# A change to a kernel

A Trainium2 kernel in Tile for eight cores. Each change is traced through the code before it is run; then its result is given, and at the end why.

## The inputs

From the reference program:

~~~python
kernel_name = 'mk_xattn_ffn_d1_seqx_r2_80f759'
_drawn_inputs = setup_float32
def setup_float32(seed: int=0):
    np.random.seed(seed)
    _w = jnp.asarray
    def _rec_inputs():
        import jax
        import jax.numpy as jnp
        _rk = jax.random.key(0)
        x = -0.000125 + 0.9999 * jax.random.normal(jax.random.fold_in(_rk, 1), (8, 100, 512), jnp.float32)
        _lenS = 100 - jax.random.randint(jax.random.fold_in(_rk, 7), (8,), 0, max(1, 100 // 4) + 1, jnp.int32)
        _lenS2 = 722 - jax.random.randint(jax.random.fold_in(_rk, 8), (8,), 0, max(1, 722 // 4) + 1, jnp.int32)
        _ctx_1024P = jax.random.normal(jax.random.fold_in(_rk, 11), (8, 16, 512), jnp.float32)
        _ctx_1024c = jax.random.dirichlet(jax.random.fold_in(_rk, 511), 0.3 * jnp.ones((16,), jnp.float32), (8, 722))
        _ctx_1024t = jnp.einsum('bsk,bkd->bsd', _ctx_1024c, _ctx_1024P)
        _ctx_1024t = _ctx_1024t * jax.lax.rsqrt(jnp.mean(jnp.square(_ctx_1024t)) + 1e-12) * 0.953939
        ctx_1024 = -1.78809e-06 + 0.0312453 * (_ctx_1024t + 0.3 * jax.random.normal(jax.random.fold_in(_rk, 611), (8, 722, 512), jnp.float32))
        return (x, ctx_1024)
    x, ctx_1024 = _rec_inputs()
    def _L0_xattn_setup():
        import jax, jax.numpy as jnp
        import numpy as np
        E, T, H, F = (16, 1024, 512, 2048)
        key = jax.random.key(0)
        kx, k1, k2, k3 = jax.random.split(key, 4)
        s = 1.0 / np.sqrt(H)
        return {'x': jax.random.normal(kx, (E, T, H), dtype=jnp.float32), 'w1': jax.random.normal(k1, (E, F, H), dtype=jnp.float32) * s, 'v1': jax.random.normal(k2, (E, F, H), dtype=jnp.float32) * s, 'w2': jax.random.normal(k3, (E, F, H), dtype=jnp.float32) * s}
    _L0_xattn_all = _L0_xattn_setup()
    _L0_xattn_in = {k: v for k, v in _L0_xattn_all.items() if k in ()}
    del _L0_xattn_all
    def _L0_ffn_setup():
        import jax, jax.numpy as jnp
        import numpy as np
        B, S, D, F, E = (2, 1024, 512, 1024, 16)
        key = jax.random.key(0)
        k = jax.random.split(key, 4)
        scale1 = float(np.sqrt(2.0 / D))
        scale2 = float(np.sqrt(2.0 / F))
        return {'h': jax.random.normal(k[0], (B, S, D), dtype=jnp.float32), 'router_w': jax.random.normal(k[1], (D, E), dtype=jnp.float32) * (1.0 / np.sqrt(D)), 'w1': jax.random.normal(k[2], (E, D, F), dtype=jnp.float32) * scale1, 'b1': jnp.zeros((E, F), dtype=jnp.float32), 'w2': jax.random.normal(k[3], (E, F, D), dtype=jnp.float32) * scale2, 'b2': jnp.zeros((E, D), dtype=jnp.float32)}
    _L0_ffn_all = _L0_ffn_setup()
    _L0_ffn_in = {k: v for k, v in _L0_ffn_all.items() if k in ('router_w', 'w1', 'b1', 'w2', 'b2')}
    del _L0_ffn_all
    return {'x': x, 'ctx_1024': ctx_1024, 'L0_ffn_router_w': _L0_ffn_in['router_w'], 'L0_ffn_w1': _L0_ffn_in['w1'], 'L0_ffn_b1': _L0_ffn_in['b1'], 'L0_ffn_w2': _L0_ffn_in['w2'], 'L0_ffn_b2': _L0_ffn_in['b2']}
def setup_float32(seed=0):
    import zlib
    import numpy as np
    out = dict(_drawn_inputs(seed))
    spreads = {'L0_ffn_b1': (0.0, 0.416), 'L0_ffn_b2': (0.0, 0.407)}
    factors = {}
    for name, (base, spread) in spreads.items():
        noise = np.random.default_rng([zlib.crc32(name.encode()), seed]).standard_normal(out[name].shape)
        drawn = base * np.exp(spread * noise) if base else spread * noise
        out[name] = jnp.asarray(drawn.astype(out[name].dtype))
    for name, factor in factors.items():
        out[name] = (out[name] * factor).astype(out[name].dtype)
    return out
def setup_inputs():
    return {k: jnp.asarray(v).astype(jnp.bfloat16) for k, v in setup_float32(0).items()}
~~~

## The kernel

This version passes the check below.

~~~python
import concourse.bass as bass
from concourse import mybir
BF = mybir.dt.bfloat16
F32 = mybir.dt.float32
U32 = mybir.dt.uint32
ACT = mybir.ActivationFunctionType
ALU = mybir.AluOpType
G = [list(range(8))]
MESH = ("core_a", "core_b", "hbm")
T, D, S, E, F = 100, 512, 722, 16, 1024
NB = 8
CAP = 256
def input_shard_spec():
    return {
        "x": (MESH, None, None),
        "ctx_1024": (MESH, None, None),
        "L0_ffn_w1": (MESH, None, None),
        "L0_ffn_b1": (MESH, None),
        "L0_ffn_w2": (MESH, None, None),
    }
def kernel(tc, ins, outs):
    nc = tc.nc
    x, ctx = ins["x"], ins["ctx_1024"]
    rw, w1, b1 = ins["L0_ffn_router_w"], ins["L0_ffn_w1"], ins["L0_ffn_b1"]
    w2, b2 = ins["L0_ffn_w2"], ins["L0_ffn_b2"]
    out = outs[0]
    SB = [min(128, S - 128 * j) for j in range(6)]
    with tc.sbuf_pool(name="sb", bufs=1) as pool, tc.psum_pool(name="ps", bufs=1) as psp:
        def sb(shape, dt, name):
            return pool.tile(shape, dt, name=name)
        def ps(shape, dt, name, tag):
            return psp.tile(shape, dt, name=name, tag=tag)
        x_sb = sb([T, D], BF, "x_sb")
        nc.sync.dma_start(out=x_sb[:], in_=x[0])
        ctx_sb = sb([128, 6, D], BF, "ctx_sb")
        cf = ctx[0]
        nc.sync.dma_start(out=ctx_sb[:, 0:2, :], in_=cf[0:256].rearrange("(q p) d -> p q d", p=128))
        nc.sync.dma_start(out=ctx_sb[:, 2:5, :], in_=cf[256:640].rearrange("(q p) d -> p q d", p=128))
        nc.sync.dma_start(out=ctx_sb[0:82, 5, :], in_=cf[640:722])
        rw_sb = sb([128, 4, E], BF, "rw_sb")
        nc.scalar.dma_start(out=rw_sb[:], in_=rw[:, :].rearrange("(k p) e -> p k e", p=128))
        b2_sb = sb([E, D], BF, "b2_sb")
        nc.scalar.dma_start(out=b2_sb[:], in_=b2[:, :])
        b1_sb = sb([1, 2, F], BF, "b1_sb")
        nc.scalar.dma_start(out=b1_sb[:], in_=b1[:, :].rearrange("(o e) f -> o e f", o=1))
        w1_sb = sb([128, 2, 4, F], BF, "w1_sb")
        w2_sb = sb([128, 2, 8, D], BF, "w2_sb")
        for e in range(2):
            nc.sync.dma_start(out=w1_sb[:, e], in_=w1[e].rearrange("(k p) f -> p k f", p=128))
        for e in range(2):
            nc.sync.dma_start(out=w2_sb[:, e], in_=w2[e].rearrange("(k p) f -> p k f", p=128))
        ones = sb([128, 128], BF, "ones")
        nc.vector.memset(ones[:], 1.0)
        onesr = sb([1, CAP], BF, "onesr")
        nc.vector.memset(onesr[:], 1.0)
        ident = sb([128, 128], BF, "ident")
        nc.gpsimd.affine_select(out=ident[:], in_=ones[:], pattern=[[-1, 128]], compare_op=ALU.is_equal,
                                fill=0.0, base=0, channel_multiplier=1)
        tri = sb([T, T], BF, "tri")
        nc.gpsimd.affine_select(out=tri[:], in_=ones[:T, :T], pattern=[[1, T]], compare_op=ALU.is_gt,
                                fill=0.0, base=0, channel_multiplier=-1)
        iota1 = sb([T, CAP], F32, "iota1")
        iota_i = sb([T, CAP], mybir.dt.int32, "iota_i")
        nc.gpsimd.iota(iota_i[:], pattern=[[1, CAP]], base=1, channel_multiplier=0)
        nc.gpsimd.tensor_copy(iota1[:], iota_i[:])
        iotab = sb([T, CAP], BF, "iotab")
        nc.gpsimd.tensor_copy(iotab[:], iota1[:])
        mhalf = sb([T, 1], F32, "mhalf")
        nc.vector.memset(mhalf[:], -0.5)
        iota0 = sb([T, E], F32, "iota0")
        nc.vector.tensor_scalar(out=iota0[:], in0=iota1[:, 0:E], scalar1=1.0, scalar2=None, op0=ALU.subtract)
        def ln_stats(src, name):
            st = sb([T, 6], F32, name + "_st")
            nc.vector.bn_stats(out=st[:], in_=src)
            mv = sb([T, 2], F32, name + "_mv")
            nc.vector.bn_aggr(out=mv[:], in_=st[:])
            ve = sb([T, 1], F32, name + "_ve")
            nc.vector.tensor_scalar(out=ve[:], in0=mv[:, 1:2], scalar1=1e-5, scalar2=None, op0=ALU.add)
            rstd = sb([T, 1], F32, name + "_rstd")
            nc.gpsimd.tensor_tensor(out=rstd[:], in0=ve[:], in1=mhalf[:], op=ALU.pow)
            return mv, rstd
        mv1, rstd1 = ln_stats(x_sb[:], "l1")
        xn32 = sb([T, D], F32, "xn32")
        nc.vector.tensor_scalar(out=xn32[:], in0=x_sb[:], scalar1=mv1[:, 0:1], scalar2=rstd1[:],
                                op0=ALU.subtract, op1=ALU.mult)
        xhl = sb([T, 2, D], BF, "xhl")
        nc.vector.tensor_copy(xhl[:, 0], xn32[:])
        nc.vector.tensor_tensor(out=xhl[:, 1], in0=xn32[:], in1=xhl[:, 0], op=ALU.subtract)
        xT_ps = ps([128, 4, T], BF, "xT_ps", "a")
        for k in range(4):
            nc.tensor.transpose(xT_ps[:, k], x_sb[:, k * 128:(k + 1) * 128], ident[:T, :T])
        xT = sb([128, 4, T], BF, "xT")
        nc.scalar.copy(xT[:], xT_ps[:])
        xhT_ps = ps([128, 2, 4, T], BF, "xhT_ps", "b")
        for i in range(2):
            for k in range(4):
                nc.tensor.transpose(xhT_ps[:, i, k], xhl[:, i, k * 128:(k + 1) * 128], ident[:T, :T])
        xhT = sb([128, 2, 4, T], BF, "xhT")
        nc.vector.tensor_copy(xhT[:], xhT_ps[:])
        x1_ps = [ps([128, 3, T], F32, f"x1_ps{i}", f"x1{i}") for i in range(2)]
        cw_ps = ps([128, 6, E], F32, "cw_ps", "cw")
        ctxT = sb([128, 6, 4, 128], BF, "ctxT")
        for j in range(6):
            n = SB[j]
            tp = ps([128, 4, 128], BF, "tp", "ab"[j % 2])
            for k in range(4):
                nc.tensor.transpose(tp[:, k, :n], ctx_sb[:n, j, k * 128:(k + 1) * 128], ident[:n, :n])
            if j % 2 == 0:
                nc.vector.tensor_copy(ctxT[:, j, :, :n], tp[:, :, :n])
            else:
                nc.scalar.copy(ctxT[:, j, :, :n], tp[:, :, :n])
            for i in range(2):
                for k in range(4):
                    nc.tensor.matmul(x1_ps[j // 3][:n, j % 3], lhsT=ctxT[:, j, k, :n], rhs=xhT[:, i, k],
                                     start=(i == 0 and k == 0), stop=(i == 1 and k == 3))
            for k in range(4):
                nc.tensor.matmul(cw_ps[:n, j], lhsT=ctxT[:, j, k, :n], rhs=rw_sb[:, k], start=(k == 0), stop=(k == 3))
        chl = sb([128, 6, 2, E], BF, "chl")
        for q, n in ((slice(0, 5), 128), (slice(5, 6), 82)):
            nc.vector.tensor_copy(chl[:n, q, 0], cw_ps[:n, q])
            nc.vector.tensor_tensor(out=chl[:n, q, 1], in0=cw_ps[:n, q], in1=chl[:n, q, 0], op=ALU.subtract)
        g32 = sb([128, 6, T], F32, "g32")
        h = sb([128, 6, T], BF, "h")
        for i, q, p, n in ((0, slice(0, 3), slice(0, 3), 128), (1, slice(3, 5), slice(0, 2), 128), (1, slice(5, 6), slice(2, 3), 82)):
            nc.scalar.activation(out=g32[:n, q], in_=x1_ps[i][:n, p], func=ACT.Gelu_apprx_tanh)
            nc.vector.tensor_tensor(out=h[:n, q], in0=x1_ps[i][:n, p], in1=g32[:n, q], op=ALU.mult)
        cs_ps = ps([T, E], F32, "cs_ps", "a")
        for k in range(4):
            nc.tensor.matmul(cs_ps[:], lhsT=ones[:, :T], rhs=rw_sb[:, k], start=(k == 0), stop=(k == 3))
        cs = sb([T, E], F32, "cs")
        nc.vector.tensor_copy(cs[:], cs_ps[:])
        x2_ps = ps([T, D], F32, "x2_ps", "b")
        lg_ps = ps([T, E], F32, "lg_ps", "lg")
        nc.tensor.matmul(x2_ps[:], lhsT=ident[:T, :T], rhs=x_sb[:], start=True, stop=False)
        for k in range(4):
            nc.tensor.matmul(lg_ps[:], lhsT=xT[:, k], rhs=rw_sb[:, k], start=(k == 0), stop=False)
        for j in range(6):
            n = SB[j]
            nc.tensor.matmul(x2_ps[:], lhsT=h[:n, j], rhs=ctx_sb[:n, j], start=False, stop=(j == 5))
        for j in range(6):
            n = SB[j]
            for i in range(2):
                nc.tensor.matmul(lg_ps[:], lhsT=h[:n, j], rhs=chl[:n, j, i], start=False, stop=(j == 5 and i == 1))
        mv2, rstd2 = ln_stats(x2_ps[:], "l2")
        xn2 = sb([T, D], BF, "xn2")
        nc.vector.tensor_scalar(out=xn2[:], in0=x2_ps[:], scalar1=mv2[:, 0:1], scalar2=rstd2[:],
                                op0=ALU.subtract, op1=ALU.mult)
        xall = sb([T, NB, D], BF, "xall")
        with tc.collective(replica_groups=G, shared_outs=[xall[:]], sems=1, stream="x") as cc:
            (r,) = cc.sems
            inc = cc.remote_dma_broadcast_einops(xall[:], xn2[:], remote_sem=r, repeat="R p f -> S p R f")
            cc.wait_inc(r, inc, acquire=[xall[:]])
        nm = sb([T, 1], F32, "nm")
        nc.vector.tensor_scalar(out=nm[:], in0=mv2[:, 0:1], scalar1=-1.0, scalar2=None, op0=ALU.mult)
        lg = sb([T, E], F32, "lg")
        nc.vector.scalar_tensor_tensor(out=lg[:], in0=cs[:], scalar=nm[:], in1=lg_ps[:], op0=ALU.mult, op1=ALU.add)
        mx = sb([T, 8], F32, "mx")
        nc.vector.max(mx[:], lg[:])
        mi = sb([T, 8], U32, "mi")
        nc.vector.max_index(mi[:], mx[:], lg[:])
        mif = sb([T, 1], F32, "mif")
        nc.vector.tensor_copy(mif[:], mi[:, 0:1])
        oh = sb([T, E], BF, "oh")
        nc.vector.tensor_scalar(out=oh[:], in0=iota0[:], scalar1=mif[:], scalar2=None, op0=ALU.is_equal)
        oall = sb([T, NB, 2], BF, "oall")
        with tc.collective(replica_groups=G, shared_outs=[oall[:]], sems=1, stream="o") as cc:
            (r,) = cc.sems
            inc = cc.remote_dma_broadcast_einops(oall[:], oh[:].rearrange("p (s e) -> p s e", s=8), remote_sem=r,
                                                 rearrange="R p S e -> S p R e")
            cc.wait_inc(r, inc, acquire=[oall[:]])
        z = sb([T, 1], F32, "z")
        nc.vector.tensor_scalar(out=z[:], in0=mx[:, 0:1], scalar1=rstd2[:], scalar2=0.5, op0=ALU.mult, op1=ALU.mult)
        th = sb([T, 1], F32, "th")
        nc.scalar.activation(out=th[:], in_=z[:], func=ACT.Tanh)
        gate = sb([T, 1], F32, "gate")
        nc.vector.tensor_scalar(out=gate[:], in0=th[:], scalar1=0.5, scalar2=0.5, op0=ALU.mult, op1=ALU.add)
        x2 = sb([T, D], F32, "x2")
        nc.scalar.copy(x2[:], x2_ps[:])
        ohT_ps = ps([E, T], BF, "ohT_ps", "a")
        nc.tensor.transpose(ohT_ps[:], oh[:], ident[:T, :T])
        ohT = sb([E, T], BF, "ohT")
        nc.vector.tensor_copy(ohT[:], ohT_ps[:])
        bb_ps = ps([T, D], F32, "bb_ps", "a")
        nc.tensor.matmul(bb_ps[:], lhsT=ohT[:], rhs=b2_sb[:], start=True, stop=True)
        res = sb([T, D], F32, "res")
        nc.vector.scalar_tensor_tensor(out=res[:], in0=bb_ps[:], scalar=gate[:], in1=x2[:], op0=ALU.mult, op1=ALU.add)
        pos_ps = ps([T, NB, 2], F32, "pos_ps", "lg")
        nc.tensor.matmul(pos_ps[:], lhsT=tri[:], rhs=oall[:], start=True, stop=False)
        for j in range(1, NB):
            nc.tensor.matmul(pos_ps[:, j:], lhsT=ones[:T, :T], rhs=oall[:, :NB - j], start=False, stop=(j == NB - 1))
        q = sb([T, NB, 2], F32, "q")
        nc.vector.scalar_tensor_tensor(out=q[:], in0=pos_ps[:], scalar=1.0, in1=oall[:], op0=ALU.add, op1=ALU.mult)
        P = sb([T, 2, NB, CAP], BF, "P")
        for e in range(2):
            for b in range(NB):
                nc.vector.tensor_scalar(out=P[:, e, b], in0=iotab[:], scalar1=q[:, b, e:e + 1], scalar2=None, op0=ALU.is_equal)
        PT = sb([128, 2, 2, NB, T], BF, "PT")
        ysb = sb([128, 2, 2, D], BF, "ysb")
        for e in range(2):
            xs = sb([128, 4, CAP], BF, f"xs{e}")
            for k in range(4):
                gp = ps([128, CAP], F32, "gp", "ab"[k % 2])
                for b in range(NB):
                    nc.tensor.matmul(gp[:], lhsT=xall[:, b, k * 128:(k + 1) * 128], rhs=P[:, e, b], start=(b == 0), stop=(b == NB - 1))
                nc.vector.tensor_copy(xs[:, k], gp[:])
            hT = sb([128, 8, CAP], BF, f"hT{e}")
            for c in range(8):
                hp = ps([128, CAP], F32, "hp", f"x1{c % 2}")
                nc.tensor.matmul(hp[:], lhsT=b1_sb[:, e, c * 128:(c + 1) * 128], rhs=onesr[:], start=True, stop=False)
                for k in range(4):
                    nc.tensor.matmul(hp[:], lhsT=w1_sb[:, e, k, c * 128:(c + 1) * 128], rhs=xs[:, k], start=False, stop=(k == 3))
                nc.scalar.activation(out=hT[:, c], in_=hp[:], func=ACT.Gelu)
            for m in range(2):
                yp = ps([128, D], F32, "yp", ["cw", "lg"][m])
                for c in range(8):
                    nc.tensor.matmul(yp[:], lhsT=hT[:, c, m * 128:(m + 1) * 128], rhs=w2_sb[:, e, c], start=(c == 0), stop=(c == 7))
                nc.vector.tensor_copy(ysb[:, e, m], yp[:])
                pt = ps([128, NB, T], BF, "pt", "ab"[m])
                for b in range(NB):
                    nc.tensor.transpose(pt[:, b], P[:, e, b, m * 128:(m + 1) * 128], ident[:T, :T])
                nc.scalar.copy(PT[:, e, m], pt[:])
        part = sb([T, NB, D], BF, "part")
        for b in range(NB):
            up = ps([T, D], F32, "up", ["a", "b", "x10", "x11"][b % 4])
            for i in range(4):
                nc.tensor.matmul(up[:], lhsT=PT[:, i // 2, i % 2, b], rhs=ysb[:, i // 2, i % 2], start=(i == 0), stop=(i == 3))
            if b % 2:
                nc.vector.tensor_copy(part[:, b], up[:])
            else:
                nc.scalar.copy(part[:, b], up[:])
        ysum = sb([T, D], BF, "ysum")
        with tc.collective(replica_groups=G, shared_outs=[ysum[:]], shared_ins=[part[:]], sems=1, stream="r") as cc:
            (r,) = cc.sems
            inc = cc.remote_dma_broadcast_einops(ysum[:], part[:], remote_sem=r, reduce="R p S f -> S p f", op=ALU.add)
            cc.wait_inc(r, inc, acquire=[ysum[:]], acquire_for_writing=[part[:]])
        fin = sb([T, D], BF, "fin")
        nc.vector.scalar_tensor_tensor(out=fin[:], in0=ysum[:], scalar=gate[:], in1=res[:], op0=ALU.mult, op1=ALU.add)
        fall = sb([T, NB, D], BF, "fall")
        with tc.collective(replica_groups=G, shared_outs=[fall[:]], sems=1, stream="f") as cc:
            (r,) = cc.sems
            inc = cc.remote_dma_broadcast_einops(fall[:], fin[:], remote_sem=r, repeat="R p f -> S p R f")
            cc.wait_inc(r, inc, acquire=[fall[:]])
        nc.sync.dma_start(out=out[:, :, :].rearrange("b t d -> t b d"), in_=fall[:])
~~~

## The check

Each version is built for the chip and then run in the instruction-level simulator with its race detector on. The run must end, and the outputs must be finite and agree with the reference within bounds. A version can fail by a data race, a semaphore race, a deadlock, NaN or inf, wrong values, a read of memory that it has not written, or a refusal by the build. The simulator fills memory that was never written with NaN and refuses most reads of bytes that still belong to an earlier tile. Tile gives a tile its slot at its first write; tiles of one tag take their slots in the order in which the code first writes them, while other ready work may be reordered; a deadlock over slots is found when the kernel is built.

## Change 1, to the kernel above

~~~diff
--- before.py
+++ after.py
@@ -3,13 +3,18 @@
 BF = mybir.dt.bfloat16
 F32 = mybir.dt.float32
 U32 = mybir.dt.uint32
+I32 = mybir.dt.int32
 ACT = mybir.ActivationFunctionType
 ALU = mybir.AluOpType
+AX = mybir.AxisListType
+ET = mybir.EngineType
 G = [list(range(8))]
 MESH = ("core_a", "core_b", "hbm")
 T, D, S, E, F = 100, 512, 722, 16, 1024
 NB = 8
 CAP = 256
+W = CAP - 2
+XW = T + E + 1
 def input_shard_spec():
     return {
         "x": (MESH, None, None),
@@ -28,47 +33,61 @@
     with tc.sbuf_pool(name="sb", bufs=1) as pool, tc.psum_pool(name="ps", bufs=1) as psp:
         def sb(shape, dt, name):
             return pool.tile(shape, dt, name=name)
-        def ps(shape, dt, name, tag):
-            return psp.tile(shape, dt, name=name, tag=tag)
+        def ps(shape, dt, name, bank):
+            return psp.tile(shape, dt, name=name, tag=f"b{bank}")
         x_sb = sb([T, D], BF, "x_sb")
         nc.sync.dma_start(out=x_sb[:], in_=x[0])
+        xw = sb([128, 4, XW], BF, "xw")
         ctx_sb = sb([128, 6, D], BF, "ctx_sb")
         cf = ctx[0]
         nc.sync.dma_start(out=ctx_sb[:, 0:2, :], in_=cf[0:256].rearrange("(q p) d -> p q d", p=128))
-        nc.sync.dma_start(out=ctx_sb[:, 2:5, :], in_=cf[256:640].rearrange("(q p) d -> p q d", p=128))
+        nc.scalar.dma_start(out=xw[:, :, T:T + E], in_=rw[:, :].rearrange("(k p) e -> p k e", p=128))
+        nc.sync.dma_start(out=ctx_sb[:, 2:4, :], in_=cf[256:512].rearrange("(q p) d -> p q d", p=128))
+        nc.sync.dma_start(out=ctx_sb[:, 4, :], in_=cf[512:640])
         nc.sync.dma_start(out=ctx_sb[0:82, 5, :], in_=cf[640:722])
-        rw_sb = sb([128, 4, E], BF, "rw_sb")
-        nc.scalar.dma_start(out=rw_sb[:], in_=rw[:, :].rearrange("(k p) e -> p k e", p=128))
-        b2_sb = sb([E, D], BF, "b2_sb")
-        nc.scalar.dma_start(out=b2_sb[:], in_=b2[:, :])
-        b1_sb = sb([1, 2, F], BF, "b1_sb")
-        nc.scalar.dma_start(out=b1_sb[:], in_=b1[:, :].rearrange("(o e) f -> o e f", o=1))
         w1_sb = sb([128, 2, 4, F], BF, "w1_sb")
         w2_sb = sb([128, 2, 8, D], BF, "w2_sb")
-        for e in range(2):
-            nc.sync.dma_start(out=w1_sb[:, e], in_=w1[e].rearrange("(k p) f -> p k f", p=128))
-        for e in range(2):
-            nc.sync.dma_start(out=w2_sb[:, e], in_=w2[e].rearrange("(k p) f -> p k f", p=128))
-        ones = sb([128, 128], BF, "ones")
+        b1_sb = sb([128, 2, F], BF, "b1_sb")
+        b2_sb = sb([128, D], BF, "b2_sb")
+        zero = sb([128, 512], BF, "zero")
+        nc.vector.memset(zero[:], 0.0)
+        ones = sb([128, CAP], BF, "ones")
         nc.vector.memset(ones[:], 1.0)
-        onesr = sb([1, CAP], BF, "onesr")
-        nc.vector.memset(onesr[:], 1.0)
+        ones32 = sb([T, 128], F32, "ones32")
+        nc.vector.memset(ones32[:], 1.0)
         ident = sb([128, 128], BF, "ident")
-        nc.gpsimd.affine_select(out=ident[:], in_=ones[:], pattern=[[-1, 128]], compare_op=ALU.is_equal,
+        nc.gpsimd.affine_select(out=ident[:], in_=ones[:, :128], pattern=[[-1, 128]], compare_op=ALU.is_equal,
                                 fill=0.0, base=0, channel_multiplier=1)
+        mhalf = sb([T, 1], F32, "mhalf")
+        nc.gpsimd.memset(mhalf[:], -0.5)
+        nc.gpsimd.memset(xw[:, :, T + E:], 1.0)
         tri = sb([T, T], BF, "tri")
         nc.gpsimd.affine_select(out=tri[:], in_=ones[:T, :T], pattern=[[1, T]], compare_op=ALU.is_gt,
                                 fill=0.0, base=0, channel_multiplier=-1)
-        iota1 = sb([T, CAP], F32, "iota1")
-        iota_i = sb([T, CAP], mybir.dt.int32, "iota_i")
-        nc.gpsimd.iota(iota_i[:], pattern=[[1, CAP]], base=1, channel_multiplier=0)
-        nc.gpsimd.tensor_copy(iota1[:], iota_i[:])
-        iotab = sb([T, CAP], BF, "iotab")
-        nc.gpsimd.tensor_copy(iotab[:], iota1[:])
-        mhalf = sb([T, 1], F32, "mhalf")
-        nc.vector.memset(mhalf[:], -0.5)
+        iota_i = sb([128, CAP], I32, "iota_i")
+        nc.gpsimd.iota(iota_i[:], pattern=[[1, CAP]], base=0, channel_multiplier=0)
         iota0 = sb([T, E], F32, "iota0")
-        nc.vector.tensor_scalar(out=iota0[:], in0=iota1[:, 0:E], scalar1=1.0, scalar2=None, op0=ALU.subtract)
+        nc.gpsimd.tensor_copy(iota0[:], iota_i[:T, :E])
+        iotab = sb([128, CAP], BF, "iotab")
+        nc.gpsimd.tensor_scalar(out=iotab[:], in0=iota_i[:], scalar1=1.0, scalar2=None, op0=ALU.add)
+        nc.gpsimd.memset(iotab[:, W:], -1.0)
+        nc.gpsimd.memset(b1_sb[:], 0.0)
+        nc.gpsimd.memset(b2_sb[:], 0.0)
+        xall = sb([128, NB, D], BF, "xall")
+        nc.gpsimd.memset(xall[96:], 0.0)
+        qs = sb([128, NB], F32, "qs")
+        nc.gpsimd.memset(qs[:], 0.0)
+        ohT = sb([128, T], BF, "ohT")
+        nc.gpsimd.memset(ohT[:], 0.0)
+        nc.scalar.dma_start(out=b2_sb[0:E, :], in_=b2[:, :])
+        nc.scalar.dma_start(out=b1_sb[0:1], in_=b1[:, :].rearrange("(o e) f -> o e f", o=1))
+        for e in range(2):
+            for i in range(2):
+                nc.sync.dma_start(out=w1_sb[:, e, :, i * 512:(i + 1) * 512],
+                                  in_=w1[e, :, i * 512:(i + 1) * 512].rearrange("(k p) f -> p k f", p=128))
+        for r in range(8):
+            z = ps([128, 512], F32, "z", r)
+            nc.tensor.matmul(z[:], lhsT=zero[:, :128], rhs=zero[:], start=True, stop=True)
         def ln_stats(src, name):
             st = sb([T, 6], F32, name + "_st")
             nc.vector.bn_stats(out=st[:], in_=src)
@@ -78,82 +97,64 @@
             nc.vector.tensor_scalar(out=ve[:], in0=mv[:, 1:2], scalar1=1e-5, scalar2=None, op0=ALU.add)
             rstd = sb([T, 1], F32, name + "_rstd")
             nc.gpsimd.tensor_tensor(out=rstd[:], in0=ve[:], in1=mhalf[:], op=ALU.pow)
-            return mv, rstd
-        mv1, rstd1 = ln_stats(x_sb[:], "l1")
-        xn32 = sb([T, D], F32, "xn32")
-        nc.vector.tensor_scalar(out=xn32[:], in0=x_sb[:], scalar1=mv1[:, 0:1], scalar2=rstd1[:],
-                                op0=ALU.subtract, op1=ALU.mult)
-        xhl = sb([T, 2, D], BF, "xhl")
-        nc.vector.tensor_copy(xhl[:, 0], xn32[:])
-        nc.vector.tensor_tensor(out=xhl[:, 1], in0=xn32[:], in1=xhl[:, 0], op=ALU.subtract)
-        xT_ps = ps([128, 4, T], BF, "xT_ps", "a")
+            nm = sb([T, 1], F32, name + "_nm")
+            nc.vector.tensor_scalar(out=nm[:], in0=mv[:, 0:1], scalar1=-1.0, scalar2=None, op0=ALU.mult)
+            return mv, rstd, nm
+        xT_ps = ps([128, 4, T], BF, "xT_ps", 2)
         for k in range(4):
             nc.tensor.transpose(xT_ps[:, k], x_sb[:, k * 128:(k + 1) * 128], ident[:T, :T])
-        xT = sb([128, 4, T], BF, "xT")
-        nc.scalar.copy(xT[:], xT_ps[:])
-        xhT_ps = ps([128, 2, 4, T], BF, "xhT_ps", "b")
-        for i in range(2):
-            for k in range(4):
-                nc.tensor.transpose(xhT_ps[:, i, k], xhl[:, i, k * 128:(k + 1) * 128], ident[:T, :T])
-        xhT = sb([128, 2, 4, T], BF, "xhT")
-        nc.vector.tensor_copy(xhT[:], xhT_ps[:])
-        x1_ps = [ps([128, 3, T], F32, f"x1_ps{i}", f"x1{i}") for i in range(2)]
-        cw_ps = ps([128, 6, E], F32, "cw_ps", "cw")
+        nc.scalar.copy(xw[:, :, :T], xT_ps[:])
+        mv1, rstd1, nm1 = ln_stats(x_sb[:], "l1")
+        dg = sb([T, 2, T], F32, "dg")
+        nc.vector.tensor_scalar(out=dg[:, 0], in0=ident[:T, :T], scalar1=nm1[:], scalar2=None, op0=ALU.mult)
+        nc.vector.tensor_scalar(out=dg[:, 1], in0=ident[:T, :T], scalar1=rstd1[:], scalar2=None, op0=ALU.mult)
+        mr_ps = ps([128, 2, T], F32, "mr_ps", 2)
+        nc.tensor.matmul(mr_ps[:], lhsT=ones32[:], rhs=dg[:], start=True, stop=True)
+        mr = sb([128, 2, T], F32, "mr")
+        nc.vector.tensor_copy(mr[:], mr_ps[:])
+        x1_ps = [ps([128, 3, XW], F32, f"x1_ps{i}", 3 + i) for i in range(2)]
         ctxT = sb([128, 6, 4, 128], BF, "ctxT")
+        t32 = sb([128, 6, T], F32, "t32")
+        g32 = sb([128, 6, T], F32, "g32")
+        h = sb([128, 6, T], BF, "h")
+        chl = sb([128, 6, 2, E], BF, "chl")
         for j in range(6):
             n = SB[j]
-            tp = ps([128, 4, 128], BF, "tp", "ab"[j % 2])
+            tp = ps([128, 4, 128], BF, "tp", j % 2)
             for k in range(4):
                 nc.tensor.transpose(tp[:, k, :n], ctx_sb[:n, j, k * 128:(k + 1) * 128], ident[:n, :n])
-            if j % 2 == 0:
+            if j in (0, 3):
                 nc.vector.tensor_copy(ctxT[:, j, :, :n], tp[:, :, :n])
             else:
                 nc.scalar.copy(ctxT[:, j, :, :n], tp[:, :, :n])
-            for i in range(2):
-                for k in range(4):
-                    nc.tensor.matmul(x1_ps[j // 3][:n, j % 3], lhsT=ctxT[:, j, k, :n], rhs=xhT[:, i, k],
-                                     start=(i == 0 and k == 0), stop=(i == 1 and k == 3))
+            xp = x1_ps[j // 3][:n, j % 3]
             for k in range(4):
-                nc.tensor.matmul(cw_ps[:n, j], lhsT=ctxT[:, j, k, :n], rhs=rw_sb[:, k], start=(k == 0), stop=(k == 3))
-        chl = sb([128, 6, 2, E], BF, "chl")
-        for q, n in ((slice(0, 5), 128), (slice(5, 6), 82)):
-            nc.vector.tensor_copy(chl[:n, q, 0], cw_ps[:n, q])
-            nc.vector.tensor_tensor(out=chl[:n, q, 1], in0=cw_ps[:n, q], in1=chl[:n, q, 0], op=ALU.subtract)
-        g32 = sb([128, 6, T], F32, "g32")
-        h = sb([128, 6, T], BF, "h")
-        for i, q, p, n in ((0, slice(0, 3), slice(0, 3), 128), (1, slice(3, 5), slice(0, 2), 128), (1, slice(5, 6), slice(2, 3), 82)):
-            nc.scalar.activation(out=g32[:n, q], in_=x1_ps[i][:n, p], func=ACT.Gelu_apprx_tanh)
-            nc.vector.tensor_tensor(out=h[:n, q], in0=x1_ps[i][:n, p], in1=g32[:n, q], op=ALU.mult)
-        cs_ps = ps([T, E], F32, "cs_ps", "a")
+                nc.tensor.matmul(xp, lhsT=ctxT[:, j, k, :n], rhs=xw[:, k], start=(k == 0), stop=(k == 3))
+            nc.vector.scalar_tensor_tensor(out=t32[:n, j], in0=mr[:n, 0], scalar=xp[:, T + E:], in1=xp[:, :T],
+                                           op0=ALU.mult, op1=ALU.add)
+            nc.vector.tensor_tensor(out=t32[:n, j], in0=t32[:n, j], in1=mr[:n, 1], op=ALU.mult)
+            nc.scalar.activation(out=g32[:n, j], in_=t32[:n, j], func=ACT.Gelu_apprx_tanh)
+            nc.vector.tensor_tensor(out=h[:n, j], in0=t32[:n, j], in1=g32[:n, j], op=ALU.mult)
+            nc.scalar.copy(chl[:n, j, 0], xp[:, T:T + E])
+            nc.vector.tensor_tensor(out=chl[:n, j, 1], in0=xp[:, T:T + E], in1=chl[:n, j, 0], op=ALU.subtract)
+        cs_ps = ps([T, E], F32, "cs_ps", 7)
         for k in range(4):
-            nc.tensor.matmul(cs_ps[:], lhsT=ones[:, :T], rhs=rw_sb[:, k], start=(k == 0), stop=(k == 3))
+            nc.tensor.matmul(cs_ps[:], lhsT=ones[:, :T], rhs=xw[:, k, T:T + E], start=(k == 0), stop=(k == 3))
         cs = sb([T, E], F32, "cs")
         nc.vector.tensor_copy(cs[:], cs_ps[:])
-        x2_ps = ps([T, D], F32, "x2_ps", "b")
-        lg_ps = ps([T, E], F32, "lg_ps", "lg")
+        x2_ps = ps([T, D], F32, "x2_ps", 5)
+        lg_ps = ps([T, E], F32, "lg_ps", 6)
         nc.tensor.matmul(x2_ps[:], lhsT=ident[:T, :T], rhs=x_sb[:], start=True, stop=False)
         for k in range(4):
-            nc.tensor.matmul(lg_ps[:], lhsT=xT[:, k], rhs=rw_sb[:, k], start=(k == 0), stop=False)
+            nc.tensor.matmul(lg_ps[:], lhsT=xw[:, k, :T], rhs=xw[:, k, T:T + E], start=(k == 0), stop=False)
         for j in range(6):
             n = SB[j]
             nc.tensor.matmul(x2_ps[:], lhsT=h[:n, j], rhs=ctx_sb[:n, j], start=False, stop=(j == 5))
-        for j in range(6):
-            n = SB[j]
             for i in range(2):
                 nc.tensor.matmul(lg_ps[:], lhsT=h[:n, j], rhs=chl[:n, j, i], start=False, stop=(j == 5 and i == 1))
-        mv2, rstd2 = ln_stats(x2_ps[:], "l2")
-        xn2 = sb([T, D], BF, "xn2")
-        nc.vector.tensor_scalar(out=xn2[:], in0=x2_ps[:], scalar1=mv2[:, 0:1], scalar2=rstd2[:],
-                                op0=ALU.subtract, op1=ALU.mult)
-        xall = sb([T, NB, D], BF, "xall")
-        with tc.collective(replica_groups=G, shared_outs=[xall[:]], sems=1, stream="x") as cc:
-            (r,) = cc.sems
-            inc = cc.remote_dma_broadcast_einops(xall[:], xn2[:], remote_sem=r, repeat="R p f -> S p R f")
-            cc.wait_inc(r, inc, acquire=[xall[:]])
-        nm = sb([T, 1], F32, "nm")
-        nc.vector.tensor_scalar(out=nm[:], in0=mv2[:, 0:1], scalar1=-1.0, scalar2=None, op0=ALU.mult)
+        mv2, rstd2, nm2 = ln_stats(x2_ps[:], "l2")
         lg = sb([T, E], F32, "lg")
-        nc.vector.scalar_tensor_tensor(out=lg[:], in0=cs[:], scalar=nm[:], in1=lg_ps[:], op0=ALU.mult, op1=ALU.add)
+        nc.vector.scalar_tensor_tensor(out=lg[:], in0=cs[:], scalar=nm2[:], in1=lg_ps[:], op0=ALU.mult, op1=ALU.add)
         mx = sb([T, 8], F32, "mx")
         nc.vector.max(mx[:], lg[:])
         mi = sb([T, 8], U32, "mi")
@@ -162,12 +163,68 @@
         nc.vector.tensor_copy(mif[:], mi[:, 0:1])
         oh = sb([T, E], BF, "oh")
         nc.vector.tensor_scalar(out=oh[:], in0=iota0[:], scalar1=mif[:], scalar2=None, op0=ALU.is_equal)
-        oall = sb([T, NB, 2], BF, "oall")
+        oall = sb([T, 2, NB], BF, "oall")
         with tc.collective(replica_groups=G, shared_outs=[oall[:]], sems=1, stream="o") as cc:
             (r,) = cc.sems
             inc = cc.remote_dma_broadcast_einops(oall[:], oh[:].rearrange("p (s e) -> p s e", s=8), remote_sem=r,
-                                                 rearrange="R p S e -> S p R e")
+                                                 rearrange="R p S e -> S p e R")
             cc.wait_inc(r, inc, acquire=[oall[:]])
+        xn2 = sb([T, D], BF, "xn2")
+        shift = sb([T, 1], F32, "shift")
+        nc.vector.tensor_tensor(out=shift[:], in0=nm2[:], in1=rstd2[:], op=ALU.mult)
+        last = nc.vector.tensor_scalar(out=xn2[:, :256], in0=x2_ps[:, :256], scalar1=mv2[:, 0:1], scalar2=rstd2[:],
+                                       op0=ALU.subtract, op1=ALU.mult)
+        nc.scalar.activation(out=xn2[:, 256:], in_=x2_ps[:, 256:], func=ACT.Identity, scale=rstd2[:], bias=shift[:])
+        with tc.collective(replica_groups=G, shared_outs=[xall[:T]], sems=1, stream="x") as cc:
+            (r,) = cc.sems
+            inc = cc.remote_dma_broadcast_einops(xall[:T], xn2[:], remote_sem=r, repeat="R p f -> S p R f")
+            cc.wait_inc(r, inc, acquire=[xall[:T]])
+        for i in range(2):
+            for e in range(2):
+                dma = nc.sync.dma_start(out=w2_sb[:, e, i * 4:(i + 1) * 4],
+                                        in_=w2[e, i * 512:(i + 1) * 512].rearrange("(k p) f -> p k f", p=128))
+                tc.add_manual_dep(dma.ins, last.ins.name,
+                                  mybir.DependencyInfo(mybir.DependencyClass.Sync, mybir.DependencyReason.DATA),
+                                  reason="the tokens leave first")
+        oflat = oall[:].rearrange("p e b -> p (e b)")
+        pos_ps = ps([T, 2 * NB], F32, "pos_ps", 6)
+        nc.tensor.matmul(pos_ps[:], lhsT=tri[:], rhs=oflat, start=True, stop=False)
+        for j in range(1, 2 * NB):
+            nc.tensor.matmul(pos_ps[:, j:], lhsT=ones[:T, :T], rhs=oflat[:, :2 * NB - j], start=False, stop=(j == 2 * NB - 1))
+        ct_ps = ps([T, 2, NB], F32, "ct_ps", 7)
+        nc.tensor.matmul(ct_ps[:], lhsT=ones[:T, :T], rhs=oflat, start=True, stop=True)
+        q = sb([T, 2 * NB], F32, "q")
+        nc.vector.scalar_tensor_tensor(out=q[:], in0=pos_ps[:], scalar=1.0, in1=oflat, op0=ALU.add, op1=ALU.mult)
+        nc.vector.tensor_tensor(out=qs[:T], in0=q[:, :NB], in1=q[:, NB:], op=ALU.add)
+        ct = sb([1, 2], F32, "ct")
+        nc.vector.reduce_sum(out=ct[:], in_=ct_ps[0:1], axis=AX.X)
+        cn = sb([1, 4], F32, "cn")
+        nc.vector.tensor_scalar(out=cn[:, 0:1], in0=ct[:, 0:1], scalar1=float(W), scalar2=None, op0=ALU.min)
+        nc.vector.tensor_scalar(out=cn[:, 1:2], in0=ct[:, 1:2], scalar1=ct[:, 0:1], scalar2=float(W), op0=ALU.add, op1=ALU.min)
+        ci = sb([1, 4], I32, "ci")
+        nc.vector.tensor_copy(ci[:, 0:1], cn[:, 0:1])
+        nc.vector.tensor_scalar(out=ci[:, 1:2], in0=cn[:, 0:1], scalar1=1.0, scalar2=None, op0=ALU.max)
+        nc.vector.tensor_scalar(out=ci[:, 2:3], in0=cn[:, 1:2], scalar1=cn[:, 0:1], scalar2=1.0, op0=ALU.subtract, op1=ALU.max)
+        nc.vector.tensor_scalar(out=ci[:, 3:4], in0=cn[:, 1:2], scalar1=1.0, scalar2=None, op0=ALU.max)
+        P = sb([128, NB, CAP], BF, "P")
+        for b in range(NB):
+            nc.vector.tensor_scalar(out=P[:, b], in0=iotab[:], scalar1=qs[:, b:b + 1], scalar2=None, op0=ALU.is_equal)
+        PT = sb([128, 2, NB, T], BF, "PT")
+        for m in range(2):
+            pt = ps([128, NB, T], BF, "pt", m)
+            for b in range(NB):
+                nc.tensor.transpose(pt[:, b], P[:T, b, m * 128:(m + 1) * 128], ident[:T, :T])
+            nc.scalar.copy(PT[:, m], pt[:])
+        def widths(engine, et, *cols):
+            return [nc.values_load(ci[0:1, c:c + 1], engines=[et], min_val=0, max_val=CAP,
+                                   skip_runtime_bounds_check_because="clamped to the slots in use") for c in cols]
+        nA, nB, nAB = widths(nc.tensor, ET.PE, 1, 2, 3)
+        sr = [nc.tensor.shape_register(i) for i in range(3)]
+        ms = nc.tensor.move_shape(sr, [[(1, nA)], [(1, nB)], [(1, nAB)]])
+        aA, aB = widths(nc.scalar, ET.Activation, 1, 2)
+        asr = [nc.scalar.shape_register(i) for i in range(2)]
+        ams = nc.scalar.move_shape(asr, [[(1, aA), (CAP, 2)], [(1, aB), (CAP, 2)]])
+        (off,) = widths(nc.vector, ET.DVE, 0)
         z = sb([T, 1], F32, "z")
         nc.vector.tensor_scalar(out=z[:], in0=mx[:, 0:1], scalar1=rstd2[:], scalar2=0.5, op0=ALU.mult, op1=ALU.mult)
         th = sb([T, 1], F32, "th")
@@ -176,68 +233,86 @@
         nc.vector.tensor_scalar(out=gate[:], in0=th[:], scalar1=0.5, scalar2=0.5, op0=ALU.mult, op1=ALU.add)
         x2 = sb([T, D], F32, "x2")
         nc.scalar.copy(x2[:], x2_ps[:])
-        ohT_ps = ps([E, T], BF, "ohT_ps", "a")
+        ohT_ps = ps([E, T], BF, "ohT_ps", 7)
         nc.tensor.transpose(ohT_ps[:], oh[:], ident[:T, :T])
-        ohT = sb([E, T], BF, "ohT")
-        nc.vector.tensor_copy(ohT[:], ohT_ps[:])
-        bb_ps = ps([T, D], F32, "bb_ps", "a")
+        nc.vector.tensor_copy(ohT[:E], ohT_ps[:])
+        bb_ps = ps([T, D], F32, "bb_ps", 7)
         nc.tensor.matmul(bb_ps[:], lhsT=ohT[:], rhs=b2_sb[:], start=True, stop=True)
         res = sb([T, D], F32, "res")
         nc.vector.scalar_tensor_tensor(out=res[:], in0=bb_ps[:], scalar=gate[:], in1=x2[:], op0=ALU.mult, op1=ALU.add)
-        pos_ps = ps([T, NB, 2], F32, "pos_ps", "lg")
-        nc.tensor.matmul(pos_ps[:], lhsT=tri[:], rhs=oall[:], start=True, stop=False)
-        for j in range(1, NB):
-            nc.tensor.matmul(pos_ps[:, j:], lhsT=ones[:T, :T], rhs=oall[:, :NB - j], start=False, stop=(j == NB - 1))
-        q = sb([T, NB, 2], F32, "q")
-        nc.vector.scalar_tensor_tensor(out=q[:], in0=pos_ps[:], scalar=1.0, in1=oall[:], op0=ALU.add, op1=ALU.mult)
-        P = sb([T, 2, NB, CAP], BF, "P")
-        for e in range(2):
+        xsA = sb([128, 4, CAP], BF, "xsA")
+        xsB = sb([128, 4, CAP], BF, "xsB")
+        xs = (xsA, xsB)
+        with tc.issue_after(ms.ins):
+            for k in range(4):
+                gp = ps([128, 2 * CAP], F32, "gp", (2, 3, 4, 7)[k])
+                gd = gp[:, :CAP].shape_from_register(sr[2])
+                for b in range(NB):
+                    nc.tensor.matmul(gd, lhsT=xall[:, b, k * 128:(k + 1) * 128],
+                                     rhs=P[:, b].shape_from_register(sr[2]), start=(b == 0), stop=(b == NB - 1))
+                nc.scalar.copy(xsA[:, k], gp[:, :CAP])
+                nc.vector.tensor_copy(xsB[:, k], gp[:, bass.ds(off, CAP)])
+            hT = [sb([128, 8, CAP], BF, f"hT{e}") for e in range(2)]
+            for e in range(2):
+                for c2 in range(4):
+                    hp = ps([128, 2, CAP], F32, "hp", (0, 1, 5, 6)[c2])
+                    for i in range(2):
+                        c = 2 * c2 + i
+                        hd = hp[:, i].shape_from_register(sr[e])
+                        nc.tensor.matmul(hd, lhsT=b1_sb[:, e, c * 128:(c + 1) * 128],
+                                         rhs=ones[:].shape_from_register(sr[e]), start=True, stop=False)
+                        for k in range(4):
+                            nc.tensor.matmul(hd, lhsT=w1_sb[:, e, k, c * 128:(c + 1) * 128],
+                                             rhs=xs[e][:, k].shape_from_register(sr[e]), start=False, stop=(k == 3))
+                    nc.scalar.activation(out=hT[e][:, 2 * c2:2 * c2 + 2], in_=hp[:], func=ACT.Gelu)
+            part, yts = [], []
+            for H in range(2):
+                yT = sb([128, 2, 2 * CAP], BF, f"yT{H}")
+                for e in range(2):
+                    yp = ps([128, 2, CAP], F32, "yp", ((2, 3), (4, 7))[H][e])
+                    for i in range(2):
+                        dk = 2 * H + i
+                        yd = yp[:, i].shape_from_register(sr[e])
+                        for c in range(8):
+                            nc.tensor.matmul(yd, lhsT=w2_sb[:, e, c, dk * 128:(dk + 1) * 128],
+                                             rhs=hT[e][:, c].shape_from_register(sr[e]), start=(c == 0), stop=(c == 7))
+                    if e == 0:
+                        nc.vector.tensor_copy(yT[:, :, :CAP], yp[:])
+                    else:
+                        nc.vector.tensor_copy(yT[:, :, bass.ds(off, CAP)], yp[:])
+                yts.append(yT)
+        fall = sb([T, NB, D], BF, "fall")
+        for H in range(2):
+            tp = ps([128, 2, 256], BF, "typ", H)
+            for m in range(2):
+                for i in range(2):
+                    nc.tensor.transpose(tp[:, m, i * 128:(i + 1) * 128], yts[H][:, i, m * 128:(m + 1) * 128], ident[:])
+            ysb = sb([128, 2, 256], BF, f"ysb{H}")
+            nc.vector.tensor_copy(ysb[:], tp[:])
+            part = sb([T, NB, 256], BF, f"part{H}")
+            for b2_ in range(4):
+                up = ps([T, 2, 256], F32, "up", (5, 6, 2, 3)[b2_])
+                for i in range(2):
+                    for m in range(2):
+                        nc.tensor.matmul(up[:, i], lhsT=PT[:, m, 2 * b2_ + i], rhs=ysb[:, m], start=(m == 0), stop=(m == 1))
+                if b2_ % 2:
+                    nc.vector.tensor_copy(part[:, 2 * b2_:2 * b2_ + 2], up[:])
+                else:
+                    nc.scalar.copy(part[:, 2 * b2_:2 * b2_ + 2], up[:])
+            yr = sb([T, NB, 256], BF, f"yr{H}")
+            with tc.collective(replica_groups=G, shared_outs=[yr[:]], sems=1, stream="r") as cc:
+                (r,) = cc.sems
+                inc = cc.remote_dma_broadcast_einops(yr[:], part[:], remote_sem=r, rearrange="R p S f -> S p R f")
+                cc.wait_inc(r, inc, acquire=[yr[:]])
+            sm = ps([T, 256], F32, "sm", (4, 7)[H])
             for b in range(NB):
-                nc.vector.tensor_scalar(out=P[:, e, b], in0=iotab[:], scalar1=q[:, b, e:e + 1], scalar2=None, op0=ALU.is_equal)
-        PT = sb([128, 2, 2, NB, T], BF, "PT")
-        ysb = sb([128, 2, 2, D], BF, "ysb")
-        for e in range(2):
-            xs = sb([128, 4, CAP], BF, f"xs{e}")
-            for k in range(4):
-                gp = ps([128, CAP], F32, "gp", "ab"[k % 2])
-                for b in range(NB):
-                    nc.tensor.matmul(gp[:], lhsT=xall[:, b, k * 128:(k + 1) * 128], rhs=P[:, e, b], start=(b == 0), stop=(b == NB - 1))
-                nc.vector.tensor_copy(xs[:, k], gp[:])
-            hT = sb([128, 8, CAP], BF, f"hT{e}")
-            for c in range(8):
-                hp = ps([128, CAP], F32, "hp", f"x1{c % 2}")
-                nc.tensor.matmul(hp[:], lhsT=b1_sb[:, e, c * 128:(c + 1) * 128], rhs=onesr[:], start=True, stop=False)
-                for k in range(4):
-                    nc.tensor.matmul(hp[:], lhsT=w1_sb[:, e, k, c * 128:(c + 1) * 128], rhs=xs[:, k], start=False, stop=(k == 3))
-                nc.scalar.activation(out=hT[:, c], in_=hp[:], func=ACT.Gelu)
-            for m in range(2):
-                yp = ps([128, D], F32, "yp", ["cw", "lg"][m])
-                for c in range(8):
-                    nc.tensor.matmul(yp[:], lhsT=hT[:, c, m * 128:(m + 1) * 128], rhs=w2_sb[:, e, c], start=(c == 0), stop=(c == 7))
-                nc.vector.tensor_copy(ysb[:, e, m], yp[:])
-                pt = ps([128, NB, T], BF, "pt", "ab"[m])
-                for b in range(NB):
-                    nc.tensor.transpose(pt[:, b], P[:, e, b, m * 128:(m + 1) * 128], ident[:T, :T])
-                nc.scalar.copy(PT[:, e, m], pt[:])
-        part = sb([T, NB, D], BF, "part")
-        for b in range(NB):
-            up = ps([T, D], F32, "up", ["a", "b", "x10", "x11"][b % 4])
-            for i in range(4):
-                nc.tensor.matmul(up[:], lhsT=PT[:, i // 2, i % 2, b], rhs=ysb[:, i // 2, i % 2], start=(i == 0), stop=(i == 3))
-            if b % 2:
-                nc.vector.tensor_copy(part[:, b], up[:])
-            else:
-                nc.scalar.copy(part[:, b], up[:])
-        ysum = sb([T, D], BF, "ysum")
-        with tc.collective(replica_groups=G, shared_outs=[ysum[:]], shared_ins=[part[:]], sems=1, stream="r") as cc:
-            (r,) = cc.sems
-            inc = cc.remote_dma_broadcast_einops(ysum[:], part[:], remote_sem=r, reduce="R p S f -> S p f", op=ALU.add)
-            cc.wait_inc(r, inc, acquire=[ysum[:]], acquire_for_writing=[part[:]])
-        fin = sb([T, D], BF, "fin")
-        nc.vector.scalar_tensor_tensor(out=fin[:], in0=ysum[:], scalar=gate[:], in1=res[:], op0=ALU.mult, op1=ALU.add)
-        fall = sb([T, NB, D], BF, "fall")
-        with tc.collective(replica_groups=G, shared_outs=[fall[:]], sems=1, stream="f") as cc:
-            (r,) = cc.sems
-            inc = cc.remote_dma_broadcast_einops(fall[:], fin[:], remote_sem=r, repeat="R p f -> S p R f")
-            cc.wait_inc(r, inc, acquire=[fall[:]])
-        nc.sync.dma_start(out=out[:, :, :].rearrange("b t d -> t b d"), in_=fall[:])
+                nc.tensor.matmul(sm[:], lhsT=ident[:T, :T], rhs=yr[:, b], start=(b == 0), stop=(b == NB - 1))
+            fin = sb([T, 256], BF, f"fin{H}")
+            cols = slice(H * 256, (H + 1) * 256)
+            nc.vector.scalar_tensor_tensor(out=fin[:], in0=sm[:], scalar=gate[:], in1=res[:, cols], op0=ALU.mult, op1=ALU.add)
+            fall = sb([T, NB, 256], BF, f"fall{H}")
+            with tc.collective(replica_groups=G, shared_outs=[fall[:]], sems=1, stream="f") as cc:
+                (r,) = cc.sems
+                inc = cc.remote_dma_broadcast_einops(fall[:], fin[:], remote_sem=r, repeat="R p f -> S p R f")
+                cc.wait_inc(r, inc, acquire=[fall[:]])
+            nc.sync.dma_start(out=out[:, :, cols].rearrange("b t d -> t b d"), in_=fall[:])
~~~

### Trace

1. Hunks in order.
   - Constants: `W = 254`, `XW = 117`.
   - PSUM tags become `b0`..`b7`.
   - Loads: `rw` lands inside `xw`, and `ctx` is split into four DMAs.
   - `b1_sb` and `b2_sb` grow to 128 zeroed partitions. `xall`, `qs` and `ohT` are padded as well.
   - Eight zero matmuls write `z`, one per bank.
   - The first normalisation moves behind the product, through `mr`.
   - `oall` becomes `[T, 2, NB]`, and the `x` collective comes after `o`.
   - `w2` loads get a manual dependency.
   - Both experts share one 256-slot buffer with run-time widths (`sr`, `off`).
   - The output goes in two halves `H`, with banks (5,6,2,3), (4,7) and 0/1.

2. Is every part of `xw` written before use? Columns 0..99 come from `nc.scalar.copy(xw[:, :, :T], xT_ps[:])`, 100..115 from the DMA, and 116 from `nc.gpsimd.memset(xw[:, :, T + E:], 1.0)`. All 117 are covered.

3. Does the moved normalisation give the same value? `xp` holds ctx·x, ctx·rw and the row sum of ctx. `mr` is ones times the diagonals, so `mr[:, 0]` is -mean per token and `mr[:, 1]` is rstd, on all 128 partitions. Then `t32 = (mr0 * sum + xp) * mr1`, which is the normalised product. The operands are `mr` in SBUF, `xp[:, :T]` as the only PSUM tensor, and a pointer scalar. The Trainium skill's PSUM page allows one PSUM tensor input on VectorE and does not count pointer scalars.

4. Does `x1_ps` fit, and do the groups clobber each other? 3·117·4 = 1404 bytes, under 2048. Group j=0 finishes (k=3) before j=1 issues its `start`. A later clear touches bits, not data, so j=0's finished sums stay. For j=5, n=82, and every read is `[:n]`.

5. Tag order, bufs=1.
   - Bank 2: z, xT_ps, mr_ps, gp(k=0), yp(H0,e0), up, up.
   - Bank 5: z, x2_ps, hp, hp, up, up.
   - Bank 6: z, lg_ps, pos_ps, hp, hp, up, up.
   - Bank 7: z, cs_ps, ct_ps, ohT_ps, bb_ps, gp(k=3), yp(H1,e1), sm(H1).
   - Banks 0/1: z, tp, tp, tp, pt, hp, hp, typ.

   Could a holder's reader need a later tile of the same tag? The last reader of `x2_ps` is `nc.scalar.copy(x2[:], x2_ps[:])`, which needs none of the hp tiles. `bb_ps` is read by `res`, before gp(k=3). No cycle appears.

6. Are slot numbers right? `oflat` index is e·8+b. j=1 adds block 0's count to blocks 1..15, and j=15 adds block 0 to block 15, so expert B starts after all of expert A. `q` is one-based for chosen tokens and 0 elsewhere. `qs` sums the two halves, at most one of which is nonzero. `iotab` holds 1..254, then -1 twice, so the value 0 never matches. Rows 100..127 of `qs` are 0, so `P` there is 0.

7. Widths, with illustrative counts A=60 and B=50: cn = (60, 110), ci = (60, 60, 50, 110). gp fills columns 0..109. xsA takes 0..255 and xsB takes 60..315. For A=0, nA=1 and off=0, so the spare A column is overwritten by the B copy. With off ≤ 254, off+256 ≤ 510, inside the 512 columns of gp and of each `yT` row. An average core has about 100 tokens, so 254 leaves room.

8. What do the unwritten columns hold? `nc.scalar.copy(xsA[:, k], gp[:, :CAP])` and `gp[:, bass.ds(off, CAP)]` read past nAB, and columns 256 on are written by no gp matmul. Those bytes keep what the earlier tiles of the bank left. NaN is excluded: every bank was filled by `nc.tensor.matmul(z[:], lhsT=zero[:, :128], rhs=zero[:], ...)`. bf16 leftovers seen as fp32 are also finite: bank 2 holds x pairs or `mr`, and banks 0/1 hold 0/1 patterns of `pt`, then ctx pairs or zero.
   Does the rule about bytes of an earlier tile refuse them? The bytes lie within gp's own current slot, and gp was first written there. Whether the refusal counts individual columns of a slot already taken over is not settled by the printed lines. This is the main open risk, and it recurs at `in_=hp[:]` and `yp[:]`.

9. Can stale columns reach the result? `yd` reads `hT` only to nA or nB. In `yT`, A's copy covers 0..255 and B's copy overwrites from off. Real slots end at nAB. Later slots up to 255 are finite and multiply zero rows of `PT`. So they contribute zero. `typ` reads columns 0..255, all written by the A copy.

10. Register shapes: is a matmul possible before its shape? `with tc.issue_after(ms.ins):` covers the gp, hp and yp matmuls on TensorE. The later `typ`, `up` and `sm` matmuls use fixed shapes. `ams` and its loads are set and never used, which is harmless. Each `values_load` reads `ci`, all four columns of which VectorE writes.

11. Padded operands: `xall[96:]` is zeroed, then `xall[:T]` arrives through a collective naming it in `shared_outs`; rows 100..127 stay 0. `b1_sb` and `b2_sb` are memset before their DMAs on overlapping rows, which Tile orders. `ohT[:E]` is overwritten and the rest stays 0. GpSimd touches only SBUF here.

12. Collectives: `"R p S e -> S p e R"` puts sender R at column R of each expert row, matching `[T, 2, NB]`. `yr` receives one 256-column block per sender, and `sm` adds eight with an identity. `part0` and `part1` are separate tiles, so half 1 does not overwrite half 0's source. The wide `fall` is created but never written, and the loop makes its own.

13. Could the w2 dependency close a cycle? The w2 DMAs wait for `last`, which needs `x2_ps`, `mv2` and `rstd2`. None of these needs w2 or a later sync-queue DMA. The queue advances.

14. SBUF sum: w1 and w2 take 16 KiB each, `xall` and the wide `fall` 8 each, `ctx_sb` 6, `ctxT` 6, and the rest about 75 together. The total is far below 208 KiB.

15. Weighing: arithmetic, slots, banks and ordering close. The riskiest access is the full-width read of `gp`, `hp` and `yp` after a run-time-width write. It is closed for NaN by the zero matmuls over all eight banks, and for values by the run-time widths of the later matmuls and the zero rows of `PT`. The remaining doubt is a refusal over leftover bytes. The forecast is a pass.

Verdict before the run: it passes the check (chance of passing: 70 in 100).

### Result

The version read memory that it had not written, or went out of bounds.

~~~text
concourse.bass_interp.WorkerFailure: Worker process crashed during simulation: 1 (exit code 1), 2 (exit code 1), 3 (exit code 1), 4 (exit code 1), 5 (exit code 1), 6 (exit code 1), 7 (exit code 1), 8 (exit code 1)
Worker 1 raised RuntimeError: Attempt to read data for psum tensor gp_468 (id: 28) accessed memory that's potentially conflicting with
- z_151 (line 37, id: 3)
- mr_ps_182 (line 37, id: 10)
(The other workers' errors are in this exception's `ra
~~~

## Trying a fix

Step 8 found it: `gp_468` is gp(k=0) in bank 2; past nAB its reads reach columns last written by `mr_ps_182` (below 200) and `z_151`. Repair: each run-time-width tile must write its full width itself, hence one zero matmul per gp, hp and yp.

~~~diff
--- before.py
+++ after.py
@@ -247,4 +247,5 @@
             for k in range(4):
                 gp = ps([128, 2 * CAP], F32, "gp", (2, 3, 4, 7)[k])
+                nc.tensor.matmul(gp[:], lhsT=zero[:, :128], rhs=zero[:], start=True, stop=True)
                 gd = gp[:, :CAP].shape_from_register(sr[2])
                 for b in range(NB):
@@ -257,4 +258,5 @@
                 for c2 in range(4):
                     hp = ps([128, 2, CAP], F32, "hp", (0, 1, 5, 6)[c2])
+                    nc.tensor.matmul(hp[:], lhsT=zero[:, :128], rhs=zero[:], start=True, stop=True)
                     for i in range(2):
                         c = 2 * c2 + i
@@ -271,4 +273,5 @@
                 for e in range(2):
                     yp = ps([128, 2, CAP], F32, "yp", ((2, 3), (4, 7))[H][e])
+                    nc.tensor.matmul(yp[:], lhsT=zero[:, :128], rhs=zero[:], start=True, stop=True)
                     for i in range(2):
                         dk = 2 * H + i
~~~

All 512 columns of each `gp`, `hp` and `yp` are now written inside the tile before any full-width read. The later `start=True` groups clear bits but no data, so columns past the run-time width stay zero and finished halves stay intact. Tag order and PSUM size do not change. The remaining risk is a fault hidden until now, chiefly the two uses of streams `r` and `f`, which no completed run has yet exercised. Chance of passing: 77 in 100.

The patched version passed the check.

The run confirms that the stale read is gone and that the two uses of streams `r` and `f` pass; the patched version was not run on a chip. The patch cures the fault: each tile writes all the columns it reads. It adds 16 full-width matmuls (four `gp`, eight `hp`, four `yp`). The `hp` and `yp` hunks were not tested alone.

## Why change 1 failed

The deciding rule is the stated check: most reads of bytes that still belong to an earlier tile are refused, and this one was. Holding the slot does not make the bytes the new tile's own; writing them does. Before the change `gp`, `hp` and `yp` were each written by matmuls over the whole tile and read at that same width, so every byte read was the tile's own.

On a chip the leftovers are finite, because the `z` matmuls and later tiles wrote the banks. They lie past the run-time widths that the later matmuls read, meet zero rows of `PT` or are overwritten, so by the code only the checker objects (not run).

The trace in hindsight. Step 8 found the place and asked the right question, then left it at "is not settled by the printed lines". It leaned on ownership passing with the slot: "gp was first written there". The stated check speaks of bytes that still belong to an earlier tile, and the matmuls, of at most 254 columns, cannot take over any column from nAB on. The shape `[128, 2 * CAP]`, the slice `gp[:, :CAP]` and the read `gp[:, bass.ds(off, CAP)]` showed this before the run. Step 15 rightly took the `z` matmuls to exclude NaN and kept the refusal as the remaining doubt, yet it still forecast a pass; those matmuls give no cover against the refusal, because `z` is itself an earlier tile. The patched version repeats the zero matmul inside each tile, where it does count.

Step 5 left out banks 3 and 4, which hold z, x1_ps, gp, yp and then two up (bank 3) or one sm (bank 4). Step 6 misread the matmul for j=1: `oflat[:, :2 * NB - j]` into `pos_ps[:, j:]` adds the count of block b-1 to block b, so block 0's count goes only to block 1 there. Only the matmuls j=1 to 15 together add it to blocks 1..15; the slot numbers that the step draws from this are still right. Step 9's finding on values holds and does not bear on the refusal. Step 8 was also wrong to list x pairs and ctx pairs among the leftovers: the 800 bytes of `mr_ps` cover all 800 of `xT_ps`, and the 1600 of `pt` cover the 1024 of `tp`, so past them lies only the zero of `z`. This does not change that the leftovers are finite, and it fits a message that does not name `xT_ps`.

To carry over. When the writes to a tile shrink, as here to a run-time width, compare the bytes written with the bytes read in that same tile; an earlier tile's fill of the same slot does not count for the new one.
